# Perceiver block: masked cross-attention, rotary self-attention and 64-expert top-8 feed-forward

A Trainium2 kernel in raw Bass, and a series of changes to it. Each change is traced through the code, then its result is given.

The kernel normalises 256 tokens and attends to the context in groups of 512 rows, visiting only the `n` groups listed in `plan` and keeping a running maximum, sum and `o_acc`. Sync streams `ctx_k` and two slots of `ctx_v`, the tensor engine transposes and multiplies, the scalar engine takes exponentials, and the vector engine rescales and accumulates. After self-attention and routing, 64 experts run in laps of 8 over the weight slots of `ring`, whose upper part doubles as `arena` during cross-attention. Each expert handles its first block of 64 slots in `bank[0]` to `bank[3]` and any further blocks in `bank[4]` and `bank[5]`; results go to `yT_s` and are mixed back into `x_sb`. Engines are ordered only by counted semaphores, several of which start from increments made by memsets.

## The inputs

The reference program's inputs, by name, type and shape:

~~~text
x: float32 [1, 256, 512]
ctx_2048: float32 [1, 4096, 512]
mask_BxS2_bk0: bool [1, 4096]
L0_attn_w_qkv: float32 [512, 1536]
L0_attn_w_out: float32 [512, 512]
L0_attn_q_gain: float32 [16]
L0_ffn_gate_w: float32 [512, 64]
L0_ffn_gate_proj_w: float32 [64, 512, 192]
L0_ffn_up_proj_w: float32 [64, 512, 192]
L0_ffn_down_proj_w: float32 [64, 192, 512]
~~~

## The kernel

This version passes the check below. Parts that the changes do not touch are left out, as marked.

~~~python
import numpy as np
import concourse.bass as bass
from concourse import mybir
from contextlib import ExitStack
F32 = mybir.dt.float32
BF16 = mybir.dt.bfloat16
F16 = mybir.dt.float16
I32 = mybir.dt.int32
U8 = mybir.dt.uint8
ALU = mybir.AluOpType
ACT = mybir.ActivationFunctionType
AX = mybir.AxisListType
P = 128
TOK, D = 256, 512
TH = TOK // P
DC = D // P
MEM = 4096
GRP = 512
NG = MEM // GRP
KC = GRP // P
HEADS, HD = 16, 32
HG = 4
EXP_N, TOPK, INTER = 64, 8, 192
TAIL = INTER - P
SLOTS = TOK * TOPK
BLK = 64
RING = 8
EPS_LN, EPS_UNIT = 1e-5, 1e-6
XSCALE = float(1.0 / np.sqrt(np.float32(D)))
BIG = 1e30
LOWEST = -3.0e38
def perceiver(nc, x, ctxm, mask, w_qkv, w_out, q_gain, gate_w, gate_proj, up_proj, down_proj,
              rope_cs, out):
    es = ExitStack()
    with es:
        def sb(name, shape, dt=F32):
            return es.enter_context(nc.sbuf_tensor(name, shape, dt))
        def sem(name):
            return es.enter_context(nc.semaphore(name))
        psum = es.enter_context(nc.psum_tensor("psum", [P, 8, 512], F32))
# ... lines 41 to 70 left out
        SLOT_W = 2 * DC * INTER + 2 * D
        ring = sb("ring", [P, RING, SLOT_W])
        XA_W = 13 * 1024
        arena = ring[:, :, :].rearrange("p r n -> p (r n)")[:, RING * SLOT_W - XA_W:]
        RING_FREE = (RING * SLOT_W - XA_W) // SLOT_W
# ... lines 76 to 100 left out
        nbias = sb("nbias", [P, TH])
        alpha = sb("alpha", [P, TH])
        r_sum = sb("r_sum", [P, TH])
        l_run = sb("l_run", [P, TH])
# ... lines 105 to 119 left out
        PAD = SLOTS + BLK
# ... lines 121 to 163 left out
        blocks = sb("blocks", [1, EXP_N], I32)
        silu = sb("silu", [P, 3, 2, BLK])
        hid = sb("hid", [P, 3, 2, BLK])
        s_x = sem("x_loaded")
        s_mask = sem("mask_loaded")
# ... lines 169 to 182 left out
        s_t = sem("ctxT_in_psum")
        s_ta = sem("ctxT_copied_act")
        s_td = sem("ctxT_copied_dve")
        s_bias = sem("bias_ready")
# ... lines 187 to 192 left out
        s_o = sem("readout_in_psum")
        s_oc = sem("readout_added")
        s_x1 = sem("x1_ready")
        s_out = sem("out_stored")
# ... lines 197 to 250 left out
        s_si = sem("silu_ready")
        s_h = sem("hidden_ready")
        s_y = sem("expert_out_in_psum")
        s_yc = sem("expert_out_copied")
        s_ogu = sem("more_gate_up_in_psum")
        s_osi = sem("more_silu_ready")
        s_oh = sem("more_hidden_ready")
        s_oy = sem("more_out_in_psum")
        s_oyc = sem("more_out_copied")
        s_ct = sem("outputs_transposed_in_psum")
        s_cta = sem("outputs_copied_act")
        s_ctd = sem("outputs_copied_dve")
        s_mm = sem("outputs_mixed")
        s_fin = sem("result_ready")
        block = es.enter_context(nc.Block())
        QK_BANKS = (6, 7, 0, 1)
        PT_BANKS = (6, 7, 0)
        def bounded(at):
            return at.with_bounds(min_val=0, max_val=SLOTS)
        class Chain:
            def __init__(self, eng, s, base=0):
                self.eng, self.s, self.base, self.n = eng, s, base, 0
            def step(self, ins, wait=True):
                self.n += 1
                ins.then_inc(self.s, 1)
                if wait:
                    self.wait()
            def wait(self):
                self.eng.wait_ge(self.s, self.base + self.n)
        ctx_rows = ctxm[0].rearrange("(g c p) d -> g p c d", g=NG, p=P)
        @block.sync
        def _(sp):
            sp.dma_start(mask_u8[:, :], mask[0].rearrange("(g n) -> g n", g=NG)).then_inc(s_mask, 16)
            sp.dma_start(x_sb[:, :, :], x[0].rearrange("(h p) d -> p h d", p=P)).then_inc(s_x, 16)
            sp.wait_ge(s_plan, 1)
            n = sp.value_load(plan[0:1, 15:16], min_val=1, max_val=NG)
            g = sp.value_load(plan[0:1, 0:1], min_val=0, max_val=NG - 1)
            sp.dma_start(ctx_k, ctx_rows[g]).then_inc(s_ck, 16)
            with sp.Fori(0, n) as i:
                gv = sp.value_load(plan[0:1, bass.ds(i, 1)], min_val=0, max_val=NG - 1)
                sp.wait_ge(s_oc, 2 * i)
                sp.dma_start(ctx_v[:, bass.ds(i % 2, 1)], ctx_rows[gv]).then_inc(s_cv, 16)
                gk = sp.value_load(plan[0:1, bass.ds(i + 1, 1)], min_val=0, max_val=NG - 1)
                sp.wait_ge(s_t, DC * (i + 1))
                sp.dma_start(ctx_k, ctx_rows[gk]).then_inc(s_ck, 16)
            def load_expert(e, r):
                slot = ring[:, r, :]
                half = DC * INTER
                gu = slot[:, 0:2 * half].rearrange("p (c n) -> p c n", c=DC)
                for dst, src in ((gu[:, :, 0:INTER], gate_proj[e].rearrange("(p c) n -> p c n", c=DC)),
                                 (gu[:, :, INTER:], up_proj[e].rearrange("(p c) n -> p c n", c=DC)),
                                 (slot[0:TAIL, 2 * half:2 * half + D], down_proj[e, TAIL:2 * TAIL, :]),
                                 (slot[TAIL:P, 2 * half:2 * half + D], down_proj[e, 0:TAIL, :]),
                                 (slot[TAIL:P, 2 * half + D:], down_proj[e, P:INTER, :])):
                    sp.dma_start(dst, src).then_inc(s_w[r], 16)
            for r in range(RING):
                if r == RING_FREE:
                    sp.wait_ge(s_x1, 2)
                load_expert(r, r)
            with sp.Fori(1, EXP_N // RING) as lap:
                for r in range(RING):
                    sp.wait_ge(s_y, lap * RING - RING + r + 1)
                    load_expert(lap * RING + r, r)
            for h in range(TH):
                sp.wait_ge(s_fin, h + 1)
                sp.dma_start(out[0, h * P:(h + 1) * P, :], x_sb[:, h]).then_inc(s_out, 16)
            sp.wait_ge(s_out, 32)
        @block.gpsimd
        def _(pool):
            ch = Chain(pool, s_gpc)
            ch.step(pool.memset(ident[:, :], 0.0), wait=False)
# ... lines 322 to 347 left out
            for r in range(RING):
                if r == RING_FREE:
                    pool.wait_ge(s_x1, 2)
                pool.memset(ring[0:TAIL, r, SLOT_W - D:], 0.0).then_inc(s_zero, 1)
            pool.memset(hid[0:TAIL, :, 1], 0.0).then_inc(s_zero, 1)
        def inverse_root(dve, ch, y, v, t):
            yi, vi = y.bitcast(I32), v.bitcast(I32)
            ch.step(dve.tensor_scalar(yi, vi, 1, None, ALU.logical_shift_right))
            ch.step(dve.tensor_scalar(yi, yi, -1.0, float(0x5F3759DF), ALU.mult, ALU.add))
            for _ in range(3):
                ch.step(dve.tensor_tensor(t, y, y, ALU.mult))
                ch.step(dve.scalar_tensor_tensor(t, t, -0.5, v, ALU.mult, ALU.mult))
                ch.step(dve.scalar_tensor_tensor(y, t, 1.5, y, ALU.add, ALU.mult))
        def layer_norm(dve, ch):
            for h in range(TH):
                ch.step(dve.bn_stats(stats[:, h, :], x_sb[:, h, :]), wait=False)
            ch.wait()
            for h in range(TH):
                ch.step(dve.bn_aggr(meanvar[:, h, :], stats[:, h, :]), wait=False)
            ch.wait()
            ch.step(dve.tensor_scalar(var_eps[:, :], meanvar[:, :, 1], EPS_LN, None, ALU.add))
            inverse_root(dve, ch, rstd[:, :], var_eps[:, :], root_t[:, :])
            for h in range(TH):
                dve.tensor_scalar(xn[:, h, :], x_sb[:, h, :], meanvar[:, h, 0:1], rstd[:, h:h + 1],
                                  ALU.subtract, ALU.mult).then_inc(s_xn, 1)
        def transpose_xn(pe, banks):
            for c in range(DC):
                for h in range(TH):
                    last = pe.transpose(banks[c // 2][:, (c % 2) * TOK + h * P:(c % 2) * TOK + (h + 1) * P],
                                        xn[:, h, c::DC], ident[:, :])
                if c % 2:
                    last.then_inc(s_xnt, 1)
        def copy_xnT(dve, done, b):
            for j in range(2):
                dve.wait_ge(s_xnt, done + j + 1)
                dve.tensor_copy(xnT[:, 2 * j:2 * j + 2, :],
                                bank[b + j].rearrange("p (c t) -> p c t", c=2)).then_inc(s_xnT, 1)
        @block.vector
        def _(dve):
            ch = Chain(dve, s_dve)
            for h in range(TH):
                dve.memset(o_acc[:, h], 0.0).then_inc(s_oc, 1)
            ch.step(dve.memset(l_run[:, :], 0.0), wait=False)
            ch.step(dve.memset(m_run[:, :], LOWEST), wait=False)
            dve.wait_ge(s_const, 4)
            ch.step(dve.tensor_copy(col_b[:, :], col_i[0:NG, :]), wait=False)
            dve.wait_ge(s_mask, 16)
            ch.step(dve.tensor_reduce(flag[:, :], mask_u8[:, :], AX.X, ALU.max))
            dve.tensor_copy(flag_b[:, :], flag[:, :]).then_inc(s_flag, 1)
            ch.step(dve.tensor_scalar(bias8[:, :], mask_u8[:, :], 1.0, BIG, ALU.subtract, ALU.mult))
            dve.wait_ge(s_pos, 1)
            ch.step(dve.tensor_scalar(pick[:, :], row8[:, :], bank[7][0:NG, 0:1], flag[:, :],
                                      ALU.is_equal, ALU.mult))
            dve.tensor_copy(pick_b[:, :], pick[:, :]).then_inc(s_pick, 1)
            ch.step(dve.tensor_scalar(any_valid[:, :], bank[7][:, 1:2], 1.0, None, ALU.min), wait=False)
            ch.step(dve.memset(plan[:, :], 0))
            dve.wait_ge(s_list, 1)
            ch.step(dve.tensor_copy(plan[0:1, 0:NG], bank[6][0:1, 0:NG]), wait=False)
            dve.tensor_scalar(plan[0:1, 15:16], bank[7][0:1, 1:2], 1.0, None, ALU.max).then_inc(s_plan, 1)
            dve.wait_ge(s_x, 16)
            layer_norm(dve, ch)
            copy_xnT(dve, 0, 4)
            def copy_ctxT(k):
                for c in (2, 3):
                    dve.wait_ge(s_t, DC * k + c + 1)
                    dve.tensor_copy(ctxT[:, c, :], bank[c][:, :]).then_inc(s_td, 1)
            dve.wait_ge(s_plan, 1)
            n = dve.value_load(plan[0:1, 15:16], min_val=1, max_val=NG)
            copy_ctxT(0)
            STEPS = 10
            with dve.Fori(0, n) as i:
                lc = Chain(dve, s_dvl, base=i * STEPS)
                dve.tensor_scalar(bias_g[:, :], bias8[:, :], pick[:, bass.ds(i, 1)], None, ALU.mult).then_inc(s_bias, 1)
                for h in range(TH):
                    hs = slice(h, h + 1)
                    dve.wait_ge(s_s, 2 * i + h + 1)
                    lc.step(dve.tensor_reduce(m_grp[:, hs], bank[4 + h][:, :], AX.X, ALU.max))
                    lc.step(dve.tensor_tensor(m_new[:, hs], m_run[:, hs], m_grp[:, hs], ALU.max))
                    lc.step(dve.tensor_tensor(m_diff[:, hs], m_run[:, hs], m_new[:, hs], ALU.subtract), wait=False)
                    dve.tensor_scalar(nbias[:, hs], m_new[:, hs], -XSCALE, None, ALU.mult).then_inc(s_nb, 1)
                    lc.wait()
                    lc.step(dve.tensor_copy(m_run[:, hs], m_new[:, hs]), wait=False)
                copy_ctxT(i + 1)
                for h in range(TH):
                    dve.wait_ge(s_pt, 2 * i + h + 1)
                    dve.tensor_copy(probsT[:, h], bank[6 + h][:, :].rearrange("p (k t) -> p k t", k=KC)).then_inc(s_ptc, 1)
                for h in range(TH):
                    hs = slice(h, h + 1)
                    dve.wait_ge(s_al, 2 * i + h + 1)
                    dve.wait_ge(s_p, 2 * i + h + 1)
                    lc.step(dve.scalar_tensor_tensor(l_run[:, hs], l_run[:, hs], alpha[:, hs], r_sum[:, hs],
                                                     ALU.mult, ALU.add), wait=False)
                    dve.wait_ge(s_o, 2 * i + h + 1)
                    dve.scalar_tensor_tensor(o_acc[:, h], o_acc[:, h], alpha[:, hs], bank[4 + h][:, :],
                                             ALU.mult, ALU.add).then_inc(s_oc, 1)
                lc.wait()
                assert lc.n == STEPS, lc.n
            dve.wait_ge(s_oc, 2 * n + 2)
            dve.wait_ge(s_ta, 2 * n + 2)
            ch.step(dve.reciprocal(o_scale[:, :], l_run[:, :]))
            ch.step(dve.tensor_scalar(o_scale[:, :], o_scale[:, :], any_valid[:, :], None, ALU.mult))
            for h in range(TH):
                dve.scalar_tensor_tensor(x_sb[:, h], o_acc[:, h], o_scale[:, h:h + 1], x_sb[:, h],
                                         ALU.mult, ALU.add).then_inc(s_x1, 1)
            dve.wait_ge(s_x1, 2)
            layer_norm(dve, ch)
            copy_xnT(dve, 2, 6)
            dve.wait_ge(s_small, 32)
            for h in range(TH):
                dve.wait_ge(s_sq, 2 * h + 2)
                ch.step(dve.tensor_reduce(head_ss[:, h], squares[:, h].rearrange("p (a d) -> p a d", d=HD), AX.X, ALU.add))
                ch.step(dve.tensor_scalar(head_ss[:, h], head_ss[:, h], EPS_UNIT, None, ALU.add))
                inverse_root(dve, ch, head_r[:, h], head_ss[:, h], head_t[:, h])
                ch.step(dve.tensor_tensor(head_r[:, h, 0:HEADS], head_r[:, h, 0:HEADS], gain_sb[:, :], ALU.mult))
                for j in range(2):
                    ch.step(dve.tensor_tensor(
                        qk_n[:, h, j * D:(j + 1) * D].rearrange("p (a d) -> p a d", d=HD),
                        bank[3 * h + j].rearrange("p (a d) -> p a d", d=HD),
                        head_r[:, h, j * HEADS:(j + 1) * HEADS].unsqueeze(2).to_broadcast([P, HEADS, HD]),
                        ALU.mult), wait=False)
                ch.wait()
                even = qk_n[:, h].rearrange("p (a d) -> p a d", d=2 * HD)
                t1, t2 = even[:, :, 0:HD // 2], even[:, :, HD // 2:HD]
                cos = cs_sb[:, h, 0, :].unsqueeze(1).to_broadcast([P, HEADS, HD // 2])
                sin = cs_sb[:, h, 1, :].unsqueeze(1).to_broadcast([P, HEADS, HD // 2])
                parts = [rot[:, n].rearrange("p (a d) -> p a d", d=HD // 2) for n in range(4)]
                for dst, t, f in zip(parts, (t1, t2, t1, t2), (cos, sin, sin, cos)):
                    ch.step(dve.tensor_tensor(dst, t, f, ALU.mult), wait=False)
                ch.wait()
# ... lines 477 to 482 left out
            def row_max(g):
                b = g % 2
                dve.wait_ge(s_sc, 4 * g + 4)
                ch.step(dve.tensor_reduce(s_max[:, b, 4:8], psum[:, 2:6, 0:2 * P], AX.X, ALU.max), wait=False)
                ch.step(dve.tensor_reduce(s_max[:, b, 0:4], psum[:, 2:6, 2 * P:3 * P], AX.X, ALU.max))
                dve.tensor_scalar(s_nmax[:, b, :], s_max[:, b, :], -1.0, None, ALU.mult).then_inc(s_nm, 1)
# ... lines 489 to 550 left out
            dve.tensor_copy(digits_b, digits).then_inc(s_dig, 1)
            for q in range(4):
                cols = slice(q * 512, (q + 1) * 512)
                ch.step(dve.tensor_scalar(owner[:, cols], slot1_row[:, cols], first1[:, :], None, ALU.is_ge))
                dve.scalar_tensor_tensor(owner[:, cols], slot1_row[:, cols], last1[:, :], owner[:, cols],
                                         ALU.is_lt, ALU.mult).then_inc(s_own, 1)
                for h in range(TH):
                    dve.wait_ge(s_sl, TH * q + h + 1)
                    dve.tensor_tensor(pick_t[:, h, cols], bank[4 + 2 * (q % 2) + h], slot1_row[:, cols], ALU.is_equal).then_inc(s_pk, 1)
                if q:
                    continue
                ch.step(dve.tensor_scalar(cnt_i[:, :], bank[2][0:1, EXP_N:2 * EXP_N], float(BLK - 1), None, ALU.add))
                ch.step(dve.tensor_scalar(cnt_i[:, :], cnt_i[:, :], -BLK, None, ALU.bitwise_and))
                ch.step(dve.tensor_scalar(cnt_i[:, :], cnt_i[:, :], float(BLK), float(4096 // BLK), ALU.max, ALU.mult))
                dve.tensor_tensor(blocks[:, :], cnt_i[:, :], bank[2][0:1, 2 * EXP_N:3 * EXP_N], ALU.add).then_inc(s_blk, 1)
            dve.wait_ge(s_rwc, 1)
            ch.step(dve.tensor_copy(rwT_a, rwT))
            ch.step(dve.tensor_tensor(rwT_r, rwT, rwT_a, ALU.subtract))
            ch.step(dve.tensor_copy(rwT_b, rwT_r))
            ch.step(dve.memset(rwT_c, 0.0))
            ch.step(dve.tensor_tensor(rwT_c[0:EXP_N], rwT_r[0:EXP_N], rwT_b[0:EXP_N], ALU.subtract), wait=False)
            ch.step(dve.tensor_copy(rwT_ab[0:EXP_N], rwT_a[0:EXP_N]), wait=False)
            dve.tensor_copy(rwT_ab[EXP_N:P], rwT_b[EXP_N:P]).then_inc(s_rp, 1)
            ch.wait()
            for c in range(SLOTS // P):
                dve.wait_ge(s_mw, c + 1)
                dve.scalar_tensor_tensor(mixT[:, c], bank[4 + c % 4][:, 0:TOK], slot1_col[:, c:c + 1], mix_w[:, c % 2],
                                         ALU.is_equal, ALU.mult).then_inc(s_mix, 1)
            ch.step(dve.memset(xgT[:, :, SLOTS:PAD], 0.0))
            for n in range(2):
                dve.memset(silu[TAIL:P, n], 0.0).then_inc(s_yc, 1)
            for n in range(2):
                dve.memset(hid[TAIL:P, n], 0.0).then_inc(s_h, 1)
            more = dve.alloc_register("dve_more")
            dve.reg_mov(more, 0)
            def hidden(b, gu):
                dve.tensor_tensor(hid[0:TAIL, b, 0], silu[0:TAIL, b, 0], gu[0:TAIL, 2 * BLK:3 * BLK], ALU.mult)
                return dve.tensor_tensor(hid[TAIL:P, b], silu[TAIL:P, b],
                                         gu[TAIL:P, BLK:3 * BLK].rearrange("p (k s) -> p k s", k=2), ALU.mult)
            with dve.Fori(0, EXP_N // RING) as lap:
                for r in range(RING):
                    e = lap * RING + r
                    row = dve.value_load(blocks[0:1, bass.ds(e, 1)], min_val=4096, max_val=4096 * 4 + SLOTS)
                    dve.wait_ge(s_si, e + 1)
                    dve.wait_ge(s_yc, e + 1)
                    hidden(r % 2, bank[r % 2]).then_inc(s_h, 1)
                    nblk = row >> 12
                    with dve.If(nblk > 1):
                        with dve.Fori(1, nblk):
                            v = dve.snap(more)
                            dve.wait_ge(s_osi, v + 1)
                            hidden(2, bank[4]).then_inc(s_oh, 1)
                            dve.reg_add(more, more, 1)
            for c in range(SLOTS // P):
                if c % 2:
                    dve.wait_ge(s_ct, c + 1)
                    dve.tensor_copy(xn[:, 1], bank[7]).then_inc(s_ctd, 1)
            for h in range(TH):
                dve.wait_ge(s_mm, h + 1)
                dve.tensor_tensor(x_sb[:, h], x_sb[:, h], bank[4 + h], ALU.add).then_inc(s_fin, 1)
        @block.scalar
        def _(act):
            act.dma_start(cs_sb[:, :, :, :], rope_cs.rearrange("(h p) a d -> p h a d", p=P)).then_inc(s_small, 16)
# ... lines 614 to 616 left out
            def copy_ctxT(k):
                for c in (0, 1):
                    act.wait_ge(s_t, DC * k + c + 1)
                    act.activation(ctxT[:, c, :], bank[c][:, :], ACT.Copy).then_inc(s_ta, 1)
            copy_ctxT(0)
            act.dma_start(wqkv_sb, w_qkv.rearrange("(p c) n -> p c n", c=DC)).then_inc(s_wq, 16)
            act.dma_start(wout_sb, w_out.rearrange("(p c) n -> p c n", c=DC)).then_inc(s_wo, 16)
            act.dma_start(gate_sb[:, :, :], gate_w.rearrange("(p c) n -> p c n", c=DC)).then_inc(s_gw, 16)
            with act.Fori(0, n) as i:
                for h in range(TH):
                    act.wait_ge(s_nb, 2 * i + h + 1)
                    act.activation(probs[:, h], bank[4 + h][:, :], ACT.Exp, bias=nbias[:, h:h + 1], scale=XSCALE,
                                   accum_out=r_sum[:, h:h + 1]).then_inc(s_p, 1)
                    act.activation(alpha[:, h:h + 1], m_diff[:, h:h + 1], ACT.Exp, scale=XSCALE).then_inc(s_al, 1)
                copy_ctxT(i + 1)
            for h in range(TH):
# ... lines 633 to 640 left out
            def self_exp(g):
                b = g % 2
                act.wait_ge(s_nm, g + 1)
                if g >= 2:
                    act.wait_ge(s_spt, 3 * (g - 1))
                for r in range(4):
                    act.activation(s_probs[:, b, r, 0:2 * P], bank[2 + r][:, 0:2 * P], ACT.Exp,
                                   bias=s_nmax[:, b, 4 + r:5 + r], accum_out=s_sum[:, b, 4 + r:5 + r]).then_inc(s_e, 1)
                    act.activation(s_probs[:, b, r, 2 * P:3 * P], bank[2 + r][:, 2 * P:3 * P], ACT.Exp,
                                   bias=s_nmax[:, b, r:r + 1], accum_out=s_sum[:, b, r:r + 1]).then_inc(s_e, 1)
# ... lines 651 to 670 left out
            act.activation(chosenT, bank[1][:, TOK:2 * TOK], ACT.Copy).then_inc(s_cT, 1)
            act.wait_ge(s_rwt, 1)
            act.activation(rwT, bank[3][:, 0:TOK], ACT.Copy).then_inc(s_rwc, 1)
            for q in range(4):
                for c in range(DC):
                    act.wait_ge(s_xg, DC * q + c + 1)
                    act.activation(xgT[:, c, q * 512:(q + 1) * 512], bank[c], ACT.Copy).then_inc(s_xgc, 1)
            for c in range(SLOTS // P):
                act.wait_ge(s_mx, c + 1)
                if c >= 2:
                    act.wait_ge(s_mix, c - 1)
                act.activation(mix_w[:, c % 2], bank[4 + c % 4][:, TOK:2 * TOK], ACT.Copy).then_inc(s_mw, 1)
            act.wait_ge(s_mix, SLOTS // P)
            more = act.alloc_register("act_more")
            act.reg_mov(more, 0)
            before = act.alloc_register("act_before")
            def silus(b, gu):
                act.activation(silu[TAIL:P, b, 0], gu[0:TAIL, 0:BLK], ACT.Silu)
                act.activation(silu[0:TAIL, b, 0], gu[TAIL:P, 0:BLK], ACT.Silu)
                return act.activation(silu[TAIL:P, b, 1], gu[0:TAIL, BLK:2 * BLK], ACT.Silu)
            def copy_out(b, at):
                return act.activation(yT_s[:, :, bass.ds(at, BLK)], b[:, 0:DC * BLK].rearrange("p (c s) -> p c s", c=DC), ACT.Copy)
            def expert(lap, r):
                e = lap * RING + r
                row = act.value_load(blocks[0:1, bass.ds(e, 1)], min_val=4096, max_val=4096 * 4 + SLOTS)
                act.wait_ge(s_gu, e + 1)
                act.wait_ge(s_h, e + 1)
                silus(r % 2, bank[r % 2]).then_inc(s_si, 1)
                if not (isinstance(lap, int) and r == 0):
                    act.wait_ge(s_y, e)
                    act.wait_ge(s_yc, e + 1)
                    act.wait_ge(s_oyc, act.snap(more))
                    at = bounded(act.snap(before))
                    copy_out(bank[2 + (r + 1) % 2], at).then_inc(s_yc, 1)
                first = bounded(row & 4095)
                act.reg_mov(before, first)
                nblk = row >> 12
                with act.If(nblk > 1):
                    with act.Fori(1, nblk) as j:
                        v = act.snap(more)
                        act.wait_ge(s_ogu, v + 1)
                        silus(2, bank[4]).then_inc(s_osi, 1)
                        act.wait_ge(s_oy, v + 1)
                        act.wait_ge(s_yc, e + 2)
                        act.wait_ge(s_oyc, v)
                        at = bounded(first + j * BLK)
                        copy_out(bank[5], at).then_inc(s_oyc, 1)
                        act.reg_add(more, more, 1)
            act.wait_ge(s_blk, 1)
            for r in range(RING):
                expert(0, r)
            with act.Fori(1, EXP_N // RING) as lap:
                for r in range(RING):
                    expert(lap, r)
            act.wait_ge(s_y, EXP_N)
            act.wait_ge(s_yc, EXP_N + 1)
            act.wait_ge(s_oyc, act.snap(more))
            at = bounded(act.snap(before))
            copy_out(bank[3], at).then_inc(s_yc, 1)
            for c in range(0, SLOTS // P, 2):
                act.wait_ge(s_ct, c + 1)
                act.activation(xn[:, 0], bank[6], ACT.Copy).then_inc(s_cta, 1)
        @block.tensor
        def _(pe):
            pe.wait_ge(s_const, 4)
            pe.wait_ge(s_flag, 1)
            pe.matmul(bank[7][0:NG, 0:1], later_b[0:NG, 0, 0:NG], flag_b[:, :], start=True, stop=True)
            pe.matmul(bank[7][:, 1:2], ones_b[0:NG, :], flag_b[:, :], start=True, stop=True).then_inc(s_pos, 1)
            pe.wait_ge(s_pick, 1)
            pe.matmul(bank[6][0:1, 0:NG], col_b[:, :], pick_b[:, :], start=True, stop=True).then_inc(s_list, 1)
            pe.wait_ge(s_xn, 2)
            transpose_xn(pe, bank[4:6])
            pe.wait_ge(s_plan, 1)
            n = pe.value_load(plan[0:1, 15:16], min_val=1, max_val=NG)
            def transpose_ctx():
                for c in range(DC):
                    for k in range(KC):
                        last = pe.transpose(bank[c][:, k * P:(k + 1) * P], ctx_k[:, k, c::DC], ident[:, :])
                    last.then_inc(s_t, 1)
            pe.wait_ge(s_ck, 16)
            transpose_ctx()
            pe.wait_ge(s_xnT, 2)
            with pe.Fori(0, n) as i:
                pe.wait_ge(s_bias, i + 1)
                pe.wait_ge(s_ta, 2 * i + 2)
                pe.wait_ge(s_td, 2 * i + 2)
                for h in range(TH):
                    pe.wait_ge(s_oc, 2 * i + h + 1)
                    pe.matmul(bank[4 + h][:, :], ones_b[0:NG, :], bias_g[:, :], start=True, stop=False)
                    for c in range(DC):
                        last = pe.matmul(bank[4 + h][:, :], xnT[:, c, h * P:(h + 1) * P], ctxT[:, c, :],
                                         start=False, stop=(c == DC - 1))
                    last.then_inc(s_s, 1)
                pe.wait_ge(s_ck, 16 * (i + 2))
                transpose_ctx()
                for h in range(TH):
                    pe.wait_ge(s_p, 2 * i + h + 1)
                    for k in range(KC):
                        last = pe.transpose(bank[6 + h][:, k * P:(k + 1) * P], probs[:, h, k * P:(k + 1) * P], ident[:, :])
                    last.then_inc(s_pt, 1)
                pe.wait_ge(s_cv, 16 * (i + 1))
                for h in range(TH):
                    pe.wait_ge(s_ptc, 2 * i + h + 1)
                    for k in range(KC):
                        last = pe.matmul(bank[4 + h][:, :], probsT[:, h, k, :], ctx_v[:, bass.ds(i % 2, 1), k, :],
                                         start=(k == 0), stop=(k == KC - 1))
                    last.then_inc(s_o, 1)
            pe.wait_ge(s_tables, 6)
            pe.wait_ge(s_ta, 2 * n + 2)
            pe.wait_ge(s_xn, 4)
            transpose_xn(pe, bank[6:8])
            pe.wait_ge(s_xnT, 4)
            pe.wait_ge(s_wq, 16)
            for h in range(TH):
                for j in range(3):
                    for c in range(DC):
                        last = pe.matmul(bank[3 * h + j], xnT[:, c, h * P:(h + 1) * P], wqkv_sb[:, c, j * D:(j + 1) * D],
                                         start=(c == 0), stop=(c == DC - 1))
# ... lines 789 to 882 left out
            def slot_numbers(q):
                pe.wait_ge(s_own, q + 1)
                for h in range(TH):
                    if q >= 2:
                        pe.wait_ge(s_pk, TH * (q - 2) + h + 1)
                    pe.matmul(bank[4 + 2 * (q % 2) + h], digits_b[:, h * P:(h + 1) * P], owner[:, q * 512:(q + 1) * 512],
                              start=True, stop=True).then_inc(s_sl, 1)
# ... lines 890 to 914 left out
            pe.wait_ge(s_mix, SLOTS // P)
            more = pe.alloc_register("pe_more")
            pe.reg_mov(more, 0)
            def gate_up(r, dst, at):
                w = ring[:, r, 0:2 * DC * INTER].rearrange("p (c n) -> p c n", c=DC)
                for part in range(3):
                    for c in range(DC):
                        last = pe.matmul(dst[:, part * BLK:(part + 1) * BLK], w[:, c, part * P:(part + 1) * P],
                                         xgT[:, c, bass.ds(at, BLK)], start=(c == 0), stop=(c == DC - 1))
                return last
            def down(r, b, dst):
                w = ring[:, r, 2 * DC * INTER:].rearrange("p (k n) -> p k n", k=2)
                for c in range(DC):
                    for k in range(2):
                        last = pe.matmul(dst[:, c * BLK:(c + 1) * BLK], w[:, k, c * P:(c + 1) * P], hid[:, b, k],
                                         start=(k == 0), stop=(k == 1))
                return last
            def expert(lap, r):
                e = lap * RING + r
                row = pe.value_load(blocks[0:1, bass.ds(e, 1)], min_val=4096, max_val=4096 * 4 + SLOTS)
                first = bounded(row & 4095)
                pe.wait_ge(s_w[r], 80 * (lap + 1))
                pe.wait_ge(s_h, e + 1)
                gate_up(r, bank[r % 2], first).then_inc(s_gu, 1)
                if not (isinstance(lap, int) and r == 0):
                    pe.wait_ge(s_h, e + 2)
                    pe.wait_ge(s_yc, e)
                    down((r - 1) % RING, (r + 1) % 2, bank[2 + (r + 1) % 2]).then_inc(s_y, 1)
                nblk = row >> 12
                with pe.If(nblk > 1):
                    with pe.Fori(1, nblk) as j:
                        v = pe.snap(more)
                        at = bounded(first + j * BLK)
                        gate_up(r, bank[4], at).then_inc(s_ogu, 1)
                        pe.wait_ge(s_oh, v + 1)
                        pe.wait_ge(s_oyc, v)
                        down(r, 2, bank[5]).then_inc(s_oy, 1)
                        pe.reg_add(more, more, 1)
            pe.wait_ge(s_zero, RING + 1)
            for r in range(RING):
                expert(0, r)
            with pe.Fori(1, EXP_N // RING) as lap:
                for r in range(RING):
                    expert(lap, r)
            pe.wait_ge(s_h, EXP_N + 2)
            pe.wait_ge(s_yc, EXP_N)
            down(RING - 1, 1, bank[3]).then_inc(s_y, 1)
            pe.wait_ge(s_yc, EXP_N + 2)
            def transpose_out(c):
                if c >= 2:
                    pe.wait_ge((s_cta, s_ctd)[c % 2], c // 2)
                for k in range(DC):
                    last = pe.transpose(bank[6 + c % 2][:, k * P:(k + 1) * P], yT_s[:, k, c * P:(c + 1) * P], ident[:, :])
                last.then_inc(s_ct, 1)
            transpose_out(0)
            for c in range(SLOTS // P):
                if c + 1 < SLOTS // P:
                    transpose_out(c + 1)
                pe.wait_ge((s_cta, s_ctd)[c % 2], c // 2 + 1)
                for h in range(TH):
                    last = pe.matmul(bank[4 + h], mixT[:, c, h * P:(h + 1) * P], xn[:, c % 2],
                                     start=(c == 0), stop=(c == SLOTS // P - 1))
                    if c == SLOTS // P - 1:
                        last.then_inc(s_mm, 1)
_INS = ['x', 'ctx_2048', 'mask_BxS2_bk0', 'L0_attn_w_qkv', 'L0_attn_w_out', 'L0_attn_q_gain', 'L0_ffn_gate_w',
        'L0_ffn_gate_proj_w', 'L0_ffn_up_proj_w', 'L0_ffn_down_proj_w']
def kernel(**inputs):
    import numpy as _np
    import concourse.bacc as _bacc
    from concourse import mybir as _mybir
    from concourse.bass_utils import run_bass_kernel_spmd as _run
    nc = _bacc.Bacc("TRN2", target_bir_lowering=False, num_devices=1)
    arrays, args = {}, []
    for name in _INS:
        a = _np.ascontiguousarray(inputs[name])
        arrays[f"in_{name}_dram"] = a
        args.append(nc.dram_tensor(f"in_{name}_dram", a.shape, _mybir.dt.from_np(a.dtype), kind="ExternalInput").ap())
    inv_freq = _np.float32(10000.0) ** (-_np.arange(HD // 2, dtype=_np.float32) / _np.float32(HD // 2))
    theta = _np.arange(TOK, dtype=_np.float32)[:, None] * inv_freq[None, :]
    arrays["rope_dram"] = _np.stack([_np.cos(theta), _np.sin(theta)], axis=1).astype(_np.float32)
    args.append(nc.dram_tensor("rope_dram", (TOK, 2, HD // 2), _mybir.dt.float32, kind="ExternalInput").ap())
    args.append(nc.dram_tensor("out_0_dram", (1, TOK, D), _mybir.dt.float32, kind="ExternalOutput").ap())
    perceiver(nc, *args)
    r = _run(nc, [arrays], core_ids=[0])
    return r.results[0]["out_0_dram"]
~~~

## The check

Each version is built for the chip and then run in the instruction-level simulator with its race detector on. The run must end, and the outputs must be finite and agree with the reference within bounds. A version can fail by a data race (a PSUM bank conflict among them), a semaphore race, a deadlock, NaN or inf, wrong values, a read of memory that it has not written, or a refusal by the build. The simulator fills memory that was never written with NaN and refuses most reads of bytes that still belong to an earlier tile.

## Change 1, to the kernel above

~~~diff
--- before.py
+++ after.py
@@ -288,7 +288,7 @@
             sp.dma_start(ctx_k, ctx_rows[g]).then_inc(s_ck, 16)
             with sp.Fori(0, n) as i:
                 gv = sp.value_load(plan[0:1, bass.ds(i, 1)], min_val=0, max_val=NG - 1)
-                sp.wait_ge(s_oc, 2 * i)
+                sp.wait_ge(s_oc, 2 * i + 1)
                 sp.dma_start(ctx_v[:, bass.ds(i % 2, 1)], ctx_rows[gv]).then_inc(s_cv, 16)
                 gk = sp.value_load(plan[0:1, bass.ds(i + 1, 1)], min_val=0, max_val=NG - 1)
                 sp.wait_ge(s_t, DC * (i + 1))
@@ -387,6 +387,7 @@
             ch = Chain(dve, s_dve)
             for h in range(TH):
                 dve.memset(o_acc[:, h], 0.0).then_inc(s_oc, 1)
+            dve.memset(alpha[:, :], 0.0).then_inc(s_oc, 1)
             ch.step(dve.memset(l_run[:, :], 0.0), wait=False)
             ch.step(dve.memset(m_run[:, :], LOWEST), wait=False)
             dve.wait_ge(s_const, 4)
@@ -442,7 +443,7 @@
                                              ALU.mult, ALU.add).then_inc(s_oc, 1)
                 lc.wait()
                 assert lc.n == STEPS, lc.n
-            dve.wait_ge(s_oc, 2 * n + 2)
+            dve.wait_ge(s_oc, 2 * n + 3)
             dve.wait_ge(s_ta, 2 * n + 2)
             ch.step(dve.reciprocal(o_scale[:, :], l_run[:, :]))
             ch.step(dve.tensor_scalar(o_scale[:, :], o_scale[:, :], any_valid[:, :], None, ALU.mult))
@@ -579,6 +580,7 @@
             ch.step(dve.memset(xgT[:, :, SLOTS:PAD], 0.0))
             for n in range(2):
                 dve.memset(silu[TAIL:P, n], 0.0).then_inc(s_yc, 1)
+            dve.memset(silu[TAIL:P, 2], 0.0).then_inc(s_oyc, 1)
             for n in range(2):
                 dve.memset(hid[TAIL:P, n], 0.0).then_inc(s_h, 1)
             more = dve.alloc_register("dve_more")
@@ -712,7 +714,7 @@
                         silus(2, bank[4]).then_inc(s_osi, 1)
                         act.wait_ge(s_oy, v + 1)
                         act.wait_ge(s_yc, e + 2)
-                        act.wait_ge(s_oyc, v)
+                        act.wait_ge(s_oyc, v + 1)
                         at = bounded(first + j * BLK)
                         copy_out(bank[5], at).then_inc(s_oyc, 1)
                         act.reg_add(more, more, 1)
@@ -724,7 +726,7 @@
                     expert(lap, r)
             act.wait_ge(s_y, EXP_N)
             act.wait_ge(s_yc, EXP_N + 1)
-            act.wait_ge(s_oyc, act.snap(more))
+            act.wait_ge(s_oyc, act.snap(more) + 1)
             at = bounded(act.snap(before))
             copy_out(bank[3], at).then_inc(s_yc, 1)
             for c in range(0, SLOTS // P, 2):
@@ -755,7 +757,7 @@
                 pe.wait_ge(s_ta, 2 * i + 2)
                 pe.wait_ge(s_td, 2 * i + 2)
                 for h in range(TH):
-                    pe.wait_ge(s_oc, 2 * i + h + 1)
+                    pe.wait_ge(s_oc, 2 * i + h + 2)
                     pe.matmul(bank[4 + h][:, :], ones_b[0:NG, :], bias_g[:, :], start=True, stop=False)
                     for c in range(DC):
                         last = pe.matmul(bank[4 + h][:, :], xnT[:, c, h * P:(h + 1) * P], ctxT[:, c, :],
@@ -947,7 +949,7 @@
                         at = bounded(first + j * BLK)
                         gate_up(r, bank[4], at).then_inc(s_ogu, 1)
                         pe.wait_ge(s_oh, v + 1)
-                        pe.wait_ge(s_oyc, v)
+                        pe.wait_ge(s_oyc, v + 1)
                         down(r, 2, bank[5]).then_inc(s_oy, 1)
                         pe.reg_add(more, more, 1)
             pe.wait_ge(s_zero, RING + 1)
~~~

The change adds a memset of `alpha` counted on `s_oc` and one of `silu[TAIL:P, 2]` counted on `s_oyc`, and raises most waits on those semaphores by one. Two things are to be checked: whether every wait on `s_oc` still stands for the same `o_acc` update, and whether the unraised `act.wait_ge(s_oyc, act.snap(more))` in `expert` leaves the `copy_out` writes to `yT_s` ordered.

On the vector engine `s_oc` receives three memset increments and then two per pass, so the update of half h in pass j brings it to 2j + h + 4. The tensor engine needs the update of pass i - 1, which is 2i + h + 2, as its wait says. Sync needs both updates of pass i - 2, which is `2 * i + 1`. After n passes the total is `2 * n + 3`.

`s_oyc` holds one memset increment plus one per further-block copy, so `act.snap(more)` covers every such copy except the newest. If the newest belongs to expert e - 1, it wrote from `first + j * BLK` with j at least 1, while the coming copy writes the 64 slots at that expert's `first`: no shared bytes.

If it belongs to an earlier expert, the copy of expert e - 2 was queued behind it. `act.wait_ge(s_yc, e + 1)` counts two memsets and e - 1 copies, ending with that one. The Trainium skill (PSUM — Partial Sum Buffer) gives the scalar engine a strict FIFO queue and increments on completion, so the further copy has landed too.

Verdict: it passes the check.

Result: the version passed the check.

## Change 2, to the kernel above

~~~diff
--- before.py
+++ after.py
@@ -711,8 +711,6 @@
                         act.wait_ge(s_ogu, v + 1)
                         silus(2, bank[4]).then_inc(s_osi, 1)
                         act.wait_ge(s_oy, v + 1)
-                        act.wait_ge(s_yc, e + 2)
-                        act.wait_ge(s_oyc, v)
                         at = bounded(first + j * BLK)
                         copy_out(bank[5], at).then_inc(s_oyc, 1)
                         act.reg_add(more, more, 1)
~~~

The change removes the scalar engine's waits on `s_yc` and `s_oyc` before `copy_out(bank[5], at)` in the loop over an expert's further blocks. Two things are to be checked: whether overlapping `copy_out` writes to `yT_s` still land in program order, and whether `s_oy` and the tensor engine's wait on `s_oyc` alone keep `bank[5]` filled before each read and unchanged during it.

In the call for expert e the scalar engine queues the copy of expert e - 1, if there is one, then per further block three Silu activations, the wait on `s_oy`, and `copy_out(bank[5], at)`. The third Silu raises `s_osi`; `dve.wait_ge(s_osi, v + 1)` holds `hidden(2, bank[4])`, whose increment passes `pe.wait_ge(s_oh, v + 1)`, and only then does `down` raise `s_oy` to v + 1.

The Trainium skill (PSUM — Partial Sum Buffer) states that the scalar queue is strict FIFO, that matmuls complete in program order, and that increments on engine instructions fire on completion. Every earlier copy is queued ahead of that Silu, so `act.wait_ge(s_oy, v + 1)` stands behind all of them.

Within the expert loop `bank[5]` is written only by `down(r, 2, bank[5])`, and its last matmul carries the `s_oy` increment, so the bank is full when the copy starts. Before block v the tensor engine passes `pe.wait_ge(s_oyc, v)`. Exactly v copies precede that block, each adding one, so all v reads have ended before the bank is rewritten.

Verdict: it passes the check.

Result: the version passed the check.

## Change 3, on top of change 1

~~~diff
--- before.py
+++ after.py
@@ -387,7 +387,6 @@
             ch = Chain(dve, s_dve)
             for h in range(TH):
                 dve.memset(o_acc[:, h], 0.0).then_inc(s_oc, 1)
-            dve.memset(alpha[:, :], 0.0).then_inc(s_oc, 1)
             ch.step(dve.memset(l_run[:, :], 0.0), wait=False)
             ch.step(dve.memset(m_run[:, :], LOWEST), wait=False)
             dve.wait_ge(s_const, 4)
@@ -701,7 +700,7 @@
                 if not (isinstance(lap, int) and r == 0):
                     act.wait_ge(s_y, e)
                     act.wait_ge(s_yc, e + 1)
-                    act.wait_ge(s_oyc, act.snap(more))
+                    act.wait_ge(s_oyc, act.snap(more) + 1)
                     at = bounded(act.snap(before))
                     copy_out(bank[2 + (r + 1) % 2], at).then_inc(s_yc, 1)
                 first = bounded(row & 4095)
~~~

The change removes the memset of `alpha` that was counted on `s_oc`, and raises the wait on `s_oyc` in the scalar engine's `expert` to `act.snap(more) + 1`. Two things are to be checked: whether the remaining increments of `s_oc` reach every count that sync, tensor and vector wait for, and whether `s_oyc` reaches `act.snap(more) + 1` at each expert, including those before any further block.

The vector engine now adds two to `s_oc` before the loop, one per `o_acc` memset, and one more per update. In pass 0 `pe.wait_ge(s_oc, 2 * i + h + 2)` asks for 2 at h = 0, which the memsets supply, and for 3 at h = 1. The third increment is the update of half 0 in pass 0, which waits for `s_o` at 1. The tensor engine raises `s_o` with the readout matmuls, further down the same pass.

So the tensor engine waits for its own later work. The scores of half 1 are never issued and `s_s` stays at 1; the vector engine needs 2 before it can reach any update. `s_nb` stays at 1, so the scalar engine stops before the exponentials of half 1, and gpsimd stays at `pool.wait_ge(s_x1, 2)`. Since n is at least 1, this pass always runs. A second fault, `dve.wait_ge(s_oc, 2 * n + 3)` against a total of 2n + 2, lies after the loop and is not reached.

At the other place the `silu` memset supplies 1 while `more` is 0, and each further copy adds one, so that count is reachable.

Verdict: it deadlocks.

Result: the version deadlocked.

~~~text
DeadlockException: Deadlock detected!
simulate(): machine quiescent with 34 timeline(s) still parked — deadlock:
  core 0 I-1315: parked on DeviceAcquire { device: Engine { engine: Activation, component: WAIT_STAGE }, role: OTHER, parts: DeviceParts { mask: 65535, mode: 0 } }
  core 0 I-1315: parked on SemWait { wait: SyncWait { sync_type: semaphore, id: 121, ant_name: Some("neg_max_ready"), wait_mode: sem_ge_reg, wait_value: None, wait_reg: Some("Activation_tmp_1312") }, receive_overhead_ns: 8 }
  core 0 I-1316: parked on DeviceAcquire { device: Engine { engine: Activation, component: WAIT_STAGE }, role: OTHER, parts: DeviceParts { mask: 65535, mode: 0 } }
  core 0 I-2755: parked on DeviceAcquire { device: Engine { engine: PE, component: WAIT_STAGE }, role: OTHER, parts: DeviceParts { mask: 65535, mode: 0 } }
[cut]
~~~

## Change 4, on top of change 2

~~~diff
--- before.py
+++ after.py
@@ -578,9 +578,9 @@
                                          ALU.is_equal, ALU.mult).then_inc(s_mix, 1)
             ch.step(dve.memset(xgT[:, :, SLOTS:PAD], 0.0))
             for n in range(2):
+                dve.memset(hid[TAIL:P, n], 0.0).then_inc(s_h, 1)
+            for n in range(2):
                 dve.memset(silu[TAIL:P, n], 0.0).then_inc(s_yc, 1)
-            for n in range(2):
-                dve.memset(hid[TAIL:P, n], 0.0).then_inc(s_h, 1)
             more = dve.alloc_register("dve_more")
             dve.reg_mov(more, 0)
             def hidden(b, gu):
@@ -698,8 +698,6 @@
                 silus(r % 2, bank[r % 2]).then_inc(s_si, 1)
                 if not (isinstance(lap, int) and r == 0):
                     act.wait_ge(s_y, e)
-                    act.wait_ge(s_yc, e + 1)
-                    act.wait_ge(s_oyc, act.snap(more))
                     at = bounded(act.snap(before))
                     copy_out(bank[2 + (r + 1) % 2], at).then_inc(s_yc, 1)
                 first = bounded(row & 4095)
@@ -721,8 +719,6 @@
                 for r in range(RING):
                     expert(lap, r)
             act.wait_ge(s_y, EXP_N)
-            act.wait_ge(s_yc, EXP_N + 1)
-            act.wait_ge(s_oyc, act.snap(more))
             at = bounded(act.snap(before))
             copy_out(bank[3], at).then_inc(s_yc, 1)
             for c in range(0, SLOTS // P, 2):
@@ -985,6 +981,8 @@
     arrays, args = {}, []
     for name in _INS:
         a = _np.ascontiguousarray(inputs[name])
+        if a.dtype == _np.bool_:
+            a = a.view(_np.uint8)
         arrays[f"in_{name}_dram"] = a
         args.append(nc.dram_tensor(f"in_{name}_dram", a.shape, _mybir.dt.from_np(a.dtype), kind="ExternalInput").ap())
     inv_freq = _np.float32(10000.0) ** (-_np.arange(HD // 2, dtype=_np.float32) / _np.float32(HD // 2))
~~~

The change zeroes the `hid` tails before the `silu` tails, drops the scalar engine's remaining `s_yc` and `s_oyc` waits before `copy_out`, and views boolean inputs as `uint8`. Two things are to be checked: whether the memsets of `silu[TAIL:P, n]` are complete before `silus` writes those bytes, and whether successive `copy_out` writes to `yT_s` stay ordered without the dropped waits.

The vector engine now issues two `hid` memsets, counted on `s_h`, and behind them two `silu` memsets, counted on `s_yc`. Before the `silus` of expert 0 the scalar engine waits for `s_gu` and `s_h` at 1. `s_h` at 1 is the memset of `hid[TAIL:P, 0]`, and the `gate_up` behind `s_gu` asks `s_h` for only that same count and `s_yc` for nothing. The memset of `silu[TAIL:P, 0]` stands two instructions later in the vector queue. It writes 128 elements on partitions 64 to 127, and `act.activation(silu[TAIL:P, b, 0], gu[0:TAIL, 0:BLK], ACT.Silu)` writes the first 64 of them. No wait orders the two writes, and a late memset would erase results.

The copy of expert e - 1 keeps only `act.wait_ge(s_y, e)`, which leads back through `s_h` and `s_si` to the `silus` of e - 1, queued before the copy of e - 2. Sixty-four copies of 64 slots starting within 0 to 2048 must overlap somewhere, and when e - 1 has one block nothing else orders its copy behind that of e - 2. Such a second fault needs two copies, hence expert 2; the `silu` conflict arises at expert 0.

Verdict: it fails with a data race.

Result: the version failed with a data race.

~~~text
RaceCondition: Single-core race (core 0)
WRITE(silu) without proper synchronization with prior op WRITE(silu) which is DVE instruction #271, but this WRITE is only synchronized with DVE instructions through #269.
Prior Instruction I-922 : DVE Memset out=[dt.float32@silu_set+24576:[[384, 64], [1, 128]]] mode=Const constant=0  update:S[expert_out_copied]++1
Current Instruction I-1500 : ACT Activation wait:S[hidden_ready]>=1 out=[dt.float32@silu_set+24576:[[384, 64], [1, 64]]] in=[dt.float32@psum_set:[[4096, 64], [1, 64]], 0, 1, 0] func=ActivationFunctionType.Silu 
~~~

## Change 5, on top of change 1

~~~diff
--- before.py
+++ after.py
@@ -701,7 +701,7 @@
                 if not (isinstance(lap, int) and r == 0):
                     act.wait_ge(s_y, e)
                     act.wait_ge(s_yc, e + 1)
-                    act.wait_ge(s_oyc, act.snap(more))
+                    act.wait_ge(s_oyc, act.snap(more) + 1)
                     at = bounded(act.snap(before))
                     copy_out(bank[2 + (r + 1) % 2], at).then_inc(s_yc, 1)
                 first = bounded(row & 4095)
@@ -757,7 +757,7 @@
                 pe.wait_ge(s_ta, 2 * i + 2)
                 pe.wait_ge(s_td, 2 * i + 2)
                 for h in range(TH):
-                    pe.wait_ge(s_oc, 2 * i + h + 2)
+                    pe.wait_ge(s_oc, 2 * i + h + 1)
                     pe.matmul(bank[4 + h][:, :], ones_b[0:NG, :], bias_g[:, :], start=True, stop=False)
                     for c in range(DC):
                         last = pe.matmul(bank[4 + h][:, :], xnT[:, c, h * P:(h + 1) * P], ctxT[:, c, :],
@@ -949,7 +949,7 @@
                         at = bounded(first + j * BLK)
                         gate_up(r, bank[4], at).then_inc(s_ogu, 1)
                         pe.wait_ge(s_oh, v + 1)
-                        pe.wait_ge(s_oyc, v + 1)
+                        pe.wait_ge(s_oyc, v)
                         down(r, 2, bank[5]).then_inc(s_oy, 1)
                         pe.reg_add(more, more, 1)
             pe.wait_ge(s_zero, RING + 1)
~~~

The change raises the `s_oyc` wait in the scalar engine's `expert` by one and lowers by one the tensor engine's waits on `s_oc` before the scores and on `s_oyc` before `down`. Two things are to be checked: whether the `o_acc` update has finished reading `bank[4 + h]` before the next scores overwrite it, and whether `copy_out` has finished reading `bank[5]` before `down` rewrites it.

Three memsets precede the updates on `s_oc`, so the update of half h in pass i - 1 is count 2i + h + 2, one above `pe.wait_ge(s_oc, 2 * i + h + 1)`. The tensor engine passes `pe.wait_ge(s_bias, i + 1)` first. That increment sits on the `bias_g` multiply opening pass i, queued behind both `o_acc` updates of pass i - 1. The Trainium skill (PSUM — Partial Sum Buffer) makes the vector and scalar queues strict FIFO with increments on completion, so `bank[4]` and `bank[5]` have been read. In pass 0 no update precedes, and `pe.wait_ge(s_xnT, 2)` covers the copies out of those banks.

With one memset on `s_oyc`, `pe.wait_ge(s_oyc, v)` leaves the newest of the v earlier copies uncounted. The line above it, `pe.wait_ge(s_oh, v + 1)`, needs `hidden` of block v, which needs `s_osi` at v + 1 from that block's third Silu. The scalar queue holds this Silu behind the newest copy, so its read of `bank[5]` has ended.

The raised wait in `expert` asks for the memset, which the vector engine issues before its expert loop, plus `more` copies, all queued earlier on the scalar engine.

Verdict: it passes the check.

Result: the version passed the check.
